# A change to a kernel

A Trainium2 kernel in raw Bass. Each change is traced through the code before it is run; then its result is given, and at the end why.

## The inputs

From the reference program:

~~~python
kernel_name = 'mk_recurrent_d4_jaxref_r8_b26b24'
~~~

The reference program's inputs, by name, type and shape:

~~~text
L0_attn_x: float32 [8, 512, 128]
L0_attn_norm_w: float32 [128]
L0_attn_in_proj_w: float32 [128, 512]
L0_attn_conv_w: float32 [256, 4]
L0_attn_conv_b: float32 [256]
L0_attn_x_proj_w: float32 [256, 40]
L0_attn_dt_proj_w: float32 [8, 256]
L0_attn_dt_proj_b: float32 [256]
L0_attn_A_log: float32 [256, 16]
L0_attn_D: float32 [256]
L0_attn_out_proj_w: float32 [256, 128]
L0_ffn_Wqkv: float32 [6, 128, 3072]
L0_ffn_q_scale: float32 [6, 64]
L0_ffn_k_scale: float32 [6, 64]
L0_ffn_Wo: float32 [6, 1024, 128]
L0_ffn_ln_g: float32 [6, 128]
L0_ffn_ln_b: float32 [6, 128]
L0_ffn_W1: float32 [6, 128, 682]
L0_ffn_b1: float32 [6, 682]
L0_ffn_W2: float32 [6, 341, 128]
L0_ffn_b2: float32 [6, 128]
L1_attn_Wq: float32 [1024, 128]
L1_attn_Wk: float32 [1024, 128]
L1_attn_Wv: float32 [1024, 128]
L1_attn_Wlr: float32 [32, 128]
L1_attn_Wbeta: float32 [32, 128]
L1_attn_Wo: float32 [128, 1024]
L1_attn_W_in_init: float32 [1, 64, 16, 64]
L1_attn_W_out_init: float32 [1, 64, 16, 64]
L1_ffn_wqkv: float32 [2, 128, 1536]
L1_ffn_q_scale: float32 [2, 64]
L1_ffn_k_scale: float32 [2, 64]
L1_ffn_wo: float32 [2, 512, 128]
L1_ffn_ln_g: float32 [2, 128]
L1_ffn_ln_b: float32 [2, 128]
L1_ffn_w1: float32 [2, 128, 682]
L1_ffn_b1: float32 [2, 682]
L1_ffn_w2: float32 [2, 341, 128]
L1_ffn_b2: float32 [2, 128]
L2_attn_gamma: float32 [128]
L2_attn_beta: float32 [128]
L2_attn_W_in: float32 [128, 512]
L2_attn_conv_w: float32 [256, 4]
L2_attn_conv_b: float32 [256]
L2_attn_W_x: float32 [256, 40]
L2_attn_W_dt: float32 [8, 256]
L2_attn_b_dt: float32 [256]
L2_attn_A_log: float32 [256, 16]
L2_attn_D_skip: float32 [256]
L2_attn_W_out: float32 [256, 128]
L2_ffn_router_w: float32 [128, 64]
L2_ffn_gate_w: float32 [64, 128, 64]
L2_ffn_up_w: float32 [64, 128, 64]
L2_ffn_down_w: float32 [64, 64, 128]
L2_ffn_shared_gate_w: float32 [128, 64]
L2_ffn_shared_up_w: float32 [128, 64]
L2_ffn_shared_down_w: float32 [64, 128]
L3_attn_Wk: float32 [128, 128]
L3_attn_bk: float32 [128]
L3_attn_Wv: float32 [128, 128]
L3_attn_bv: float32 [128]
L3_attn_ln_g: float32 [128]
L3_attn_ln_b: float32 [128]
L3_attn_Wo: float32 [128, 128]
L3_attn_bo: float32 [128]
L3_ffn_Wr: float32 [128, 8]
L3_ffn_br: float32 [8]
L3_ffn_W_up: float32 [4, 128, 341]
L3_ffn_b_up: float32 [4, 341]
L3_ffn_W_down: float32 [8, 341, 128]
L3_ffn_b_down: float32 [8, 128]
~~~

## The kernel

This version passes the check below. Parts that the changes do not touch are left out, as marked.

~~~python
from contextlib import ExitStack, contextmanager
import numpy as np
import concourse.bass as bass
from concourse import mybir
F32 = mybir.dt.float32
BF16 = mybir.dt.bfloat16
I32 = mybir.dt.int32
ALU = mybir.AluOpType
ACT = mybir.ActivationFunctionType
AX = mybir.AxisListType
P = 128
C = 128
BATCH, SEQ = 8, 512
TT = SEQ // P
NT = BATCH * TT
EPS = 1e-5
DH = 64
# ... lines 18 to 21 left out
def furthest(*waits):
    last = {}
    for w in waits:
        n = w[0].name
        if n not in last or w.offset > last[n].offset:
            last[n] = w
    return list(last.values())
class Count:
    def __init__(self, sem, keys, past=None):
        self.sem, self.keys, self.past = sem, list(keys), past
        self.per = len(self.keys)
        self.index = {k: i for i, k in enumerate(self.keys)}
        assert len(self.index) == self.per
    def __call__(self, it, key, back=0):
        if self.past and (key not in self.index or self.per + self.index[key] < back):
# ... lines 37 to 41 left out
        wait = Wait((self.sem, it * self.per + offset))
        wait.offset = offset
        return wait
class Banks:
    def __init__(self, sem, name, tensors, keys, past=None):
# ... lines 47 to 50 left out
        self.full = [Count(sem(f"{name}{i}_full"), keys[i::n], past) for i in range(n)]
        self.empty = [Count(sem(f"{name}{i}_empty"), keys[i::n], past) for i in range(n)]
    def at(self, key):
        return self.tensors[self.where[key]]
    def free(self, it, key):
        return self.empty[self.where[key]](it, key, 1)
    def written(self, it, key, ago=0):
        s = self.full[self.where.get(key, 0)]
        return s(it, key, ago * s.per)
    def read(self, it, key, ago=0):
        s = self.empty[self.where.get(key, 0)]
        return s(it, key, ago * s.per)
    def last_in_banks(self, keys):
        last = {}
# ... lines 65 to 70 left out
    def all_read(self, it, keys, ago=0):
        return [self.read(it, k, ago) for k in self.last_in_banks(keys)]
    def all_written(self, it, keys, ago=0):
# ... lines 74 to 76 left out
    def empty_of(self, key):
        return self.empty[self.where[key]].sem
class Room:
# ... lines 80 to 84 left out
    def sb(self, name, shape, dt=F32):
        return self.ctx.enter_context(self.nc.sbuf_tensor(f"{self.name}_{name}", shape, dt))
    def ps(self, name, shape, dt=F32):
        return self.ctx.enter_context(self.nc.psum_tensor(f"{self.name}_{name}", shape, dt))
    def sem(self, name):
        s = self.ctx.enter_context(self.nc.semaphore(f"{self.name}_{name}"))
        self.sems.append(s)
        return s
    def count(self, name, keys):
        s = Count(self.sem(name), keys, self.past)
        self.counts.append(s)
        return s
# ... lines 97 to 115 left out
def spread(ap, dim, n):
    shape = list(ap.shape)
    shape.insert(dim, n)
    return ap.unsqueeze(dim).broadcast_to(shape)
# ... lines 120 to 132 left out
def rotary_constants(window):
# ... lines 134 to 139 left out
    scale = np.power(base[None, :], ((t - f(SEQ // 2)) / f(window // 2))[:, None]).astype(f)
    cos, sin = np.cos(freqs).astype(f), np.sin(freqs).astype(f)
    full = lambda a, b: np.concatenate([a, b], 1)
    tabs = [full(cos, cos) * full(scale, scale), full(-sin, sin) * full(scale, scale),
            full(cos, cos) / full(scale, scale), full(-sin, sin) / full(scale, scale)]
    tabs = np.stack(tabs, 0).reshape(4, TT, P, DH)
# ... lines 146 to 155 stand in the diff
    full = np.zeros(a.shape[:-2] + (n * p, a.shape[-1]), a.dtype)
    full[..., :a.shape[-2], :] = a
    full = full.reshape(a.shape[:-2] + (n, p, a.shape[-1]))
    return np.ascontiguousarray(np.moveaxis(full, -3, -2))
def lay_out_attention(inputs, prefix, names):
    get = {k: np.asarray(inputs[f"{prefix}_{v}"]) for k, v in names.items()}
    depth, hid2 = get["b1"].shape
    b1 = by_partition(get["b1"].reshape(depth, 2, hid2 // 2, 1))
# ... lines 164 to 173 left out
def lay_out_mamba(inputs, prefix, names):
# ... lines 175 to 177 left out
    shift = get["shift"].reshape(model, 1) if "shift" in get else np.zeros_like(gain)
# ... lines 179 to 196 left out
def lay_out_ttt(inputs):
    get = lambda n: np.asarray(inputs[f"L1_attn_{n}"])
    cont = np.ascontiguousarray
    H, N = 16, 64
    win, wout = get("W_in_init")[0], get("W_out_init")[0]
    pairs = lambda a: cont(a.reshape(N, H // 2, 2, N))
# ... lines 203 to 211 left out
def lay_out_moe(inputs):
    get = lambda n: np.asarray(inputs[f"L2_ffn_{n}"])
    cont = np.ascontiguousarray
    E, I = 64, 64
# ... lines 216 to 227 left out
def lay_out_quat(inputs):
# ... lines 229 to 231 left out
    rows = np.concatenate([by_comp(get("bk")), by_comp(get("bv")), get("bo")]).reshape(1, 3 * C)
    position = np.arange(1, SEQ + 1).astype(np.float32)
    return {"wk": cont(by_comp(get("Wk")).T), "wv": cont(by_comp(get("Wv")).T), "wo": by_comp(cont(get("Wo").T)),
            "rows": cont(rows), "ln": cont(np.stack([by_comp(get("ln_g")), by_comp(get("ln_b"))], 1)),
            "isq": cont((1.0 / np.sqrt(position)).astype(np.float32).reshape(TT, P).T)}
def local_attention_net(nc, g, name, heads, window, depth, w):
# ... lines 238 to 244 stand in the diff
    def early(tt):
        return [("proj", tt, "q", 0), ("proj", tt, "k", 0)]
    def turns_of(tt, chunks):
        return [("turn", tt, what, c) for c in chunks for what in "qk"]
    def late(tt):
        steps = []
        for c in range(1, n_chunks):
            steps += [("proj", tt, "q", c), ("proj", tt, "k", c)]
            if c == 1:
# ... lines 254 to 269 stand in the diff
        for i, s in enumerate(a):
            out.append(s)
            upto = (i + 1) * len(b) // len(a)
            out += b[done:upto]
# ... lines 274 to 280 stand in the diff
    gates, ups = FEED[4:4 + nhc], FEED[4 + nhc:]
    SIDE = [merged(late(1) + early(2) + last_turns(1), FEED[:2]),
            merged(late(2) + early(3) + last_turns(2), FEED[2:4]),
# ... lines 284 to 307 stand in the diff
        n = lag(step) - lag(other) + sequences
        assert 0 <= n <= 1
        return n
    def sequence(step, b):
        return b if lag(step) == 0 else (b - lag(step)) % BATCH
    CHUNKS = [s for s in MAIN if s[0] == "proj" and s[2] != "v"]
# ... lines 314 to 320 stand in the diff
        wo = r.sb("wo", [P, pairs, C])
        w1 = r.sb("w1", [P, 2 * hid])
        w2 = r.sb("w2", [P, nhc, C])
        b1 = r.sb("b1", [P, 2, nhc])
        b2 = r.sb("b2", [P, C])
        ln = r.sb("ln", [P, 2])
# ... lines 327 to 333 stand in the diff
        qs = r.sb("qs", [P, QN, 8, DH])
        sq = r.sb("sq", [P, QN, 8, DH])
        m1 = r.sb("m1", [P, 2, 8, DH])
        m2 = r.sb("m2", [P, 2, 8, DH])
# ... lines 338 to 353 stand in the diff
        rstd = r.sb("rstd", [P, TT])
        xn = r.sb("xn", [P, TT, C])
        hnT = r.sb("hnT", [P, SEQ])
        gate = r.sb("gate", [P, nhc, SEQ])
        hh = r.sb("hh", [P, nhc, SEQ])
        y = r.sb("y", [P, TT, C])
# ... lines 360 to 375 stand in the diff
            loaded = r.sem("loaded")
            qkv_ready = r.sem("qkv_ready")
            wo_ready = r.sem("wo_ready")
            feed_ready = r.sem("feed_ready")
            zeroed = r.sem("zeroed")
            table_ready = r.sem("table_ready")
            passed = r.sem("passed")
# ... lines 383 to 398 stand in the diff
            xn_ready = r.count("xn_ready", fed)
            x2_ready = r.count("x2_ready", fed)
            FEED_DMAS = 5
            last_v = n_chunks - 1
# ... lines 403 to 412 left out
            def _(e):
                r.give_credit(e)
                def load_qkv(one, *sem):
                    e.dma_start(wqkv[:], w["wqkv"][one].rearrange("o c n -> c (o n)")).then_inc(qkv_ready, 16)
                    e.dma_start(scales[:], w["scales"][one].broadcast_to([P, 2 * DH])).then_inc(qkv_ready, 16)
                if STEPS is BEFORE:
                    e.dma_start(rope[:], w["rope"]).then_inc(loaded, 16)
                    e.dma_start(mask[:], w["mask"]).then_inc(loaded, 16)
                    e.dma_start(ln[:], w["ln"][0:1].rearrange("o p a -> p (o a)")).then_inc(loaded, 16)
                    load_qkv(slice(0, 1))
                    e.wait_ge(loaded, 48)
# ... lines 424 to 435 stand in the diff
                    e.dma_start(w2[:], flat(w["w2"][one])).then_inc(feed_ready, 16)
# ... lines 437 to 442 stand in the diff
                    load_qkv(bass.ds((l + 1) % depth, 1))
# ... lines 444 to 455 stand in the diff
                        kind = step[0]
                        if kind == "fetch":
                            e.wait_ge(*x2_ready(it, ("down",), x2_ready.per))
                            e.wait_ge(*ring.written(it, ("shift",), 1))
                            e.sem_inc(passed, 1)
                            e.tensor_copy(xb[:, 1:, :],
                                          g.f[:, bass.ds(sequence(step, b) * TT, TT), :]).then_inc(xb_ready.sem, 1)
                        elif kind == "layer" and last:
                            e.wait_ge(table_ready, 1 if l is None else l + 1)
                            e.sem_inc(passed, 1)
                        elif kind == "proj" and step[2] != "v":
# ... lines 467 to 478 left out
                            turn = ("turn",) + CHUNKS[q - QN][1:]
# ... lines 480 to 488 left out
            def _(e):
                def body(e, it, b, l, last):
                    for step in STEPS:
                        kind = step[0]
                        if kind == "shift":
                            for done in ring.all_written(it, [s for s in uses if s[0] == "proj" and s[1] == TT - 1]):
                                e.wait_ge(*done)
                            e.wait_ge(*ring.written(it, step))
                            e.activation(hT[:], ring.at(step)[:], ACT.Copy).then_inc(ring.empty_of(step), 1)
                        elif kind == "proj" and step[2] != "v":
                            s = CHUNKS.index(step) % QN
                            e.wait_ge(*normed(it, step, QN))
                            e.wait_ge(*ring.written(it, step))
                            e.activation(sq[:, s], ring.at(step)[:], ACT.Square)
                            e.activation(qs[:, s], ring.at(step)[:], ACT.Copy).then_inc(ring.empty_of(step), 1)
# ... lines 504 to 559 stand in the diff
                            e.activation(hnT[:], ring.at(step)[:], ACT.Identity, bias=ln[:, 1:2],
                                         scale=ln[:, 0:1]).then_inc(ring.empty_of(step), 1)
                        elif kind == "gate":
                            c = step[1]
                            n = hid_chunks[c][1]
                            e.wait_ge(*ring.read(it, ("up", c), 1))
                            e.wait_ge(*ring.written(it, step))
                            e.activation(gate[0:n, c], ring.at(step)[0:n], ACT.Gelu,
                                         bias=b1[0:n, 1, c:c + 1]).then_inc(ring.empty_of(step), 1)
                        elif kind == "end":
                            e.wait_ge(feed_ready, (l + 1) * (16 * FEED_DMAS))
                            e.sem_inc(passed, 1)
# ... lines 572 to 577 stand in the diff
                        if kind == "layer" and last:
                            if l is None:
                                e.wait_ge(loaded, 48)
                            e.wait_ge(qkv_ready, 32 if l is None else (l + 1) * 32)
                            e.wait_ge(*normed(it, ("proj", TT - 1, "k", n_chunks - 1)))
# ... lines 583 to 592 left out
                        elif kind == "proj" and step[2] != "v":
# ... lines 594 to 598 left out
                            e.wait_ge(*ring.read(it, step))
                            e.wait_ge(*normed(it, step, 2))
                            src = qs[:, CHUNKS.index(step) % QN]
                            e.tensor_tensor(m2[:, s, :, 0:h2], src[:, :, h2:DH], spread(sin[:, 0:h2], 1, 8), ALU.mult)
                            e.tensor_tensor(m2[:, s, :, h2:DH], src[:, :, 0:h2], spread(sin[:, h2:DH], 1, 8), ALU.mult)
# ... lines 604 to 656 stand in the diff
                                e.wait_ge(*xb_ready(it, ("fetch",), 1))
                            e.wait_ge(*ring.written(it, step))
                            e.tensor_tensor(tile, ring.at(step)[:, 0:C], tile, ALU.add).then_inc(ring.empty_of(step), 1)
                        elif kind == "fshift":
                            e.wait_ge(*ring.written(it, ("fturn",), 1))
                            e.wait_ge(*ring.written(it, step))
                            e.tensor_copy(xn[:], ring.at(step).rearrange("p (t c) -> p t c", t=TT)).then_inc(ring.empty_of(step), 1)
# ... lines 664 to 692 left out
                        elif kind == "end":
                            e.wait_ge(feed_ready, (l + 1) * (16 * FEED_DMAS))
                            e.sem_inc(passed, 1)
                go_round(e, body)
            @block.tensor
            def _(e):
# ... lines 699 to 705 stand in the diff
                            if l is None:
                                e.wait_ge(zeroed, 1)
                            e.wait_ge(*xb_ready(it, ("fetch",)))
                            for tt in range(TT):
                                cols = slice(tt * P, tt * P + P)
# ... lines 711 to 713 left out
                            a.then_inc(full, 1)
                        elif kind == "proj":
# ... lines 716 to 719 left out
                            col = "qkv".index(what) * inner + 512 * c
                            e.wait_ge(*ring.read(it, ("shift",), ago(step, ("shift",))))
                            e.matmul(bank[:], hT[:, tt * P:tt * P + P], wqkv[:, col:col + 512],
                                     start=True, stop=True).then_inc(full, 1)
                        elif kind == "turn":
                            _, tt, what, c = step
                            chunk = ("proj",) + step[1:]
                            q = CHUNKS.index(chunk)
                            e.wait_ge(*normed(it, chunk, normed.per * ago(step, chunk)))
                            for j in range(4):
# ... lines 730 to 790 stand in the diff
                        elif kind == "fshift":
                            for done in furthest(*[ring.read(it, ("out", tt), ago(step, ("out", tt))) for tt in range(TT)]):
                                e.wait_ge(*done)
# ... lines 794 to 823 left out
        for part, steps in (("before", BEFORE), ("main", MAIN), ("after", AFTER)):
            with stage(nc, f"{name}_{part}") as r:
                programs(r, steps)
def mamba_net(nc, g, name, w, center, residual):
    inner, states, rank, taps = 256, 16, 8, 4
    D2 = inner // P
    rows = rank + 2 * states
    INS = [("in", c) for c in range(2 * D2)]
    RING = [("turn",)] + INS + [("dbc",)] + [("dt", d) for d in range(D2)]
# ... lines 833 to 836 left out
    def merged(a, b):
        out, done = [], 0
        for i, s in enumerate(a):
# ... lines 840 to 842 left out
            done = upto
        return out
    with stage(nc, name) as r:
# ... lines 846 to 878 left out
        ring = r.banks("ring", [r.ps("ring0", [P, 512]), r.ps("ring1", [P, 512])], RING)
# ... lines 880 to 885 left out
        passed = r.sem("passed")
# ... lines 887 to 907 left out
        def sequences(e, front, back):
            def both(b, par):
# ... lines 910 to 964 left out
        def _(e):
# ... lines 966 to 971 left out
            def front(b, par, kind, key=None):
# ... lines 973 to 984 left out
                elif kind == "in":
# ... lines 986 to 988 left out
                    if d == 0:
                        for c in range(D2):
                            e.wait_ge(*convolved(b, c))
                            e.activation(uc[:, par, c], conv[:, c], ACT.Silu,
                                         bias=cols[:, c, taps:taps + 1]).then_inc(activated.sem, 1)
# ... lines 994 to 1095 left out
        def _(e):
            e.wait_ge(loaded, 16 * (N_DMA - 1))
            def front(b, par, kind, key=None):
# ... lines 1099 to 1101 left out
                bank, full = ring.at(step), ring.full_of(step)
# ... lines 1103 to 1148 left out
def ttt_net(nc, g, name, w):
    H, CH = 16, 64
    HP, NCHUNK, SP2 = H // 2, SEQ // CH, BATCH // 2
    LR_BASE, WD_BASE = 0.001, 0.9
    with ExitStack() as shared:
        sb = lambda n, shape: shared.enter_context(nc.sbuf_tensor(f"{name}_{n}", shape, F32))
# ... lines 1155 to 1157 left out
        with stage(nc, name + "p") as r:
# ... lines 1159 to 1162 left out
            rows = r.sb("rows", [4 * H, 2 * H, 64])
# ... lines 1164 to 1236 left out
        F = [(what, j) for what in ("qT", "kT", "vT", "kn", "vn") for j in range(2)]
        Z = [(what, j) for what in ("zq", "zk") for j in range(2)]
        B = [(what, j) for what in ("pn", "oT", "a", "gout", "goutT", "gin") for j in range(2)] + [("out", 0)]
        STEP = range(SP2)
        keys = [(0, k) for k in F + Z] + [(SP2 - 1, k) for k in B]
        for i in range(1, SP2):
            keys += [(i, k) for k in F + Z] + [(i - 1, k) for k in B]
        with stage(nc, name) as r:
# ... lines 1245 to 1247 left out
            wo = r.sb("wo", [P, HP, C])
# ... lines 1249 to 1252 left out
            qT = r.sb("qT", [P, 2, HP, 2, CH])
            kT = r.sb("kT", [P, 2, HP, 2, CH])
# ... lines 1255 to 1262 left out
            oT = r.sb("oT", [P, HP, 2 * CH])
            pa = r.sb("pa", [P, 2, HP, 64])
            sums = r.sb("sums", [P, 2, HP])
# ... lines 1266 to 1268 left out
            ring = r.banks("ring", [r.ps(f"ring{i}", [P, 512]) for i in range(NB)], keys)
# ... lines 1270 to 1272 left out
            exped = r.count("exped", [(i, q) for i in STEP for q in "qk"])
# ... lines 1274 to 1280 left out
            passed = r.sem("passed")
# ... lines 1282 to 1294 left out
            def steps(e, front, back):
# ... lines 1296 to 1519 left out
            def _(e):
# ... lines 1521 to 1525 left out
                def front(c, i, k):
                    what, j = k
                    par = i % 2
                    bank, full = ring.at((i, k)), ring.full_of((i, k))
                    need = [free(c, i, k)]
                    if what in ("qT", "kT", "vT"):
# ... lines 1532 to 1534 left out
                        for q in range(4):
                            col = (4 * j + q) * P
# ... lines 1537 to 1613 left out
def moe_net(nc, g, name, w):
    E, I, G, TG, K, CAP, SCALE = 64, 64, 8, 4, 8, 64, 2.5
    EG, NP = E // G, E // 2
    RING = [("turn",), ("logits",), ("pos",), ("wturn",)]
# ... lines 1618 to 1621 left out
    with stage(nc, name) as r:
# ... lines 1623 to 1632 left out
        score = r.sb("score", [P, TT, E])
        groups = r.sb("groups", [P, TT, 16])
        best = r.sb("best", [P, TT, 8])
        out_groups = r.sb("out_groups", [P, TT, 8])
        rest = r.sb("rest", [P, TT, 16])
# ... lines 1638 to 1650 left out
        ring = r.banks("ring", [r.ps(f"ring{i}", [P, 512]) for i in range(NB)], RING)
        acc = r.ps("acc", [P, 512])
        JS = list(range(NP + 1))
        loaded = r.sem("loaded")
        zeroed = r.sem("zeroed")
        passed = r.sem("passed")
# ... lines 1657 to 1661 left out
        down = r.count("down", JS)
# ... lines 1663 to 1860 left out
        sb = lambda n, shape: shared.enter_context(nc.sbuf_tensor(f"{name}_{n}", shape, F32))
        keys = sb("keys", [P, NT, C])
# ... lines 1863 to 1867 left out
        wo = sb("wo", [P, C])
        rows = sb("rows", [P, 3, C])
# ... lines 1870 to 1878 left out
            ring = r.banks("ring", [r.ps(f"ring{i}", [P, 512]) for i in range(3)], ["turn", "k", "v"])
# ... lines 1880 to 1988 left out
            ring = r.banks("ring", [r.ps(f"ring{i}", [P, 512]) for i in range(2)], ["turn", "out"])
            passed = r.sem("passed")
# ... lines 1991 to 2059 left out
def route_net(nc, g, name, w):
    E, NGRP, F = 8, 4, 341
# ... lines 2062 to 2065 left out
        sb = lambda n, shape, dt=F32: shared.enter_context(nc.sbuf_tensor(f"{name}_{n}", shape, dt))
# ... lines 2067 to 2155 left out
            before = r.sb("before", [P, E, NT])
# ... lines 2157 to 2231 left out
            xb = r.sb("xb", [P, SEQ])
# ... lines 2233 to 2236 left out
            ring = r.banks("ring", [r.ps(f"ring{i}", [P, 512]) for i in range(NB)], USES)
            passed = r.sem("passed")
# ... lines 2239 to 2346 left out
        xb = r.sb("xb", [P, 2, TT, C])
# ... lines 2348 to 2443 left out
        g.ident, g.down1, g.last1 = const["ident"], const["down1"], const["last1"]
        g.ones, g.before, g.upto = const["ones"], const["before"], const["upto"]
        g.ident_bf = ctx.enter_context(nc.sbuf_tensor("ident_bf", [P, P], BF16))
# ... lines 2447 to 2479 left out
        return nc.dram_tensor(name, a.shape, mybir.dt.from_np(a.dtype), kind="ExternalInput").ap()
# ... lines 2481 to 2490 left out
    for net, window in (("L0_ffn", 32), ("L1_ffn", 64)):
# ... lines 2492 to 2500 left out
~~~

## The check

Each version is built for the chip and then run in the instruction-level simulator with its race detector on. The run must end, and the outputs must be finite and agree with the reference within bounds. A version can fail by a data race, a semaphore race, a deadlock, NaN or inf, wrong values, a read of memory that it has not written, or a refusal by the build. The simulator fills memory that was never written with NaN and refuses most reads of bytes that still belong to an earlier tile.

## Change 1, to the kernel above

~~~diff
--- before.py
+++ after.py
@@ -146,10 +146,11 @@
     return np.ascontiguousarray(tabs.transpose(2, 0, 1, 3)).astype(f)
 def window_mask(window):
     i = np.arange(P)[:, None]
-    j = np.arange(-window, P)[None, :]
-    seen = (j <= i) & (j >= i - window)
-    both = np.stack([seen & (j >= 0), seen], 1)
-    both = np.concatenate([both[:, :, window:], both[:, :, :window], both], 2)
+    c = np.arange(P)[None, :]
+    own = (c <= i) & (c >= i - window)
+    before = c >= i + P - window
+    both = np.stack([own, own | before], 1)
+    both = np.concatenate([both, both], 2)
     return np.where(both, 0.0, MASKED).astype(mybir.dt.np(BF16))
 def by_partition(a, p=P):
     n = -(-a.shape[-2] // p)
@@ -238,7 +239,7 @@
     inner = heads * DH
     n_chunks = inner // 512
     pairs = heads // 2
-    keys = window + P
+    groups = pairs // 2
     hid = w["w1"].shape[2] // 2
     hid_chunks = [(o, min(P, hid - o)) for o in range(0, hid, P)]
     nhc = len(hid_chunks)
@@ -254,16 +255,21 @@
                 steps += turns_of(tt, [0])
         return steps + [("proj", tt, "v", c) for c in range(n_chunks)]
     def last_turns(tt):
-        return turns_of(tt, range(1 if n_chunks > 1 else 0, n_chunks)) + [("kcarry", tt)]
+        return turns_of(tt, range(1 if n_chunks > 1 else 0, n_chunks))
     def attend_steps(tt):
-        steps = [("score", tt, 0), ("score", tt, 1)]
-        for j in range(pairs):
-            steps.append(("flip", tt, j))
-            if j + 2 < pairs:
-                steps.append(("score", tt, j + 2))
-            if j:
-                steps.append(("value", tt, j - 1))
-        steps.append(("value", tt, pairs - 1))
+        steps = [("score", tt, 0), ("score", tt, 1), ("norm", tt, 0)]
+        for u in range(groups):
+            steps.append(("flip", tt, u))
+            if u + 2 < groups:
+                steps.append(("score", tt, u + 2))
+            if u + 1 < groups:
+                steps.append(("norm", tt, u + 1))
+            if u > 1:
+                steps.append(("ocopy", tt, u - 2))
+            steps.append(("unflip", tt, u))
+            if u:
+                steps.append(("value", tt, u - 1))
+        steps += [("ocopy", tt, groups - 2), ("value", tt, groups - 1)]
         return steps
     def merged(a, b):
         out, done = [], 0
@@ -274,7 +280,7 @@
             done = upto
         return out
     def finish_steps(tt):
-        return [("oturn", tt, u) for u in range(pairs // 4)] + [("out", tt)]
+        return [("ocopy", tt, groups - 1), ("out", tt)]
     START = [("layer",), ("shift",)]
     FEED = ([("fshift",), ("rstd",), ("xn",), ("fturn",)] + [("gate", c) for c in range(nhc)] + [("up", c) for c in range(nhc)] +
             [("down",)])
@@ -284,24 +290,23 @@
             [("fetch",)] + late(3)[:-1] + gates + late(3)[-1:] + START + early(0) + last_turns(3),
             merged(late(0) + early(1) + last_turns(0), ups)]
     DELAY = 2
-    MAIN, TAIL = [], pairs // 2 if n_chunks > 1 else 0
+    MAIN, TAIL = [], 4 if n_chunks > 1 else 0
     for tt in range(TT):
-        first, rest = attend_steps(tt)[:3], attend_steps(tt)[3:]
+        first, rest = attend_steps(tt)[:4], attend_steps(tt)[4:]
         turns = finish_steps((tt - 1) % TT)
         MAIN += first[:2] + turns[:-1] + first[2:] + rest[:1] + turns[-1:] + merged(rest[1:len(rest) - TAIL], SIDE[tt]) + rest[len(rest) - TAIL:]
-        MAIN.append(("vcarry", (tt + 1) % TT))
     if TAIL:
         for tt in range(1, TT):
             for j in range(2):
                 MAIN.remove(("score", tt, j))
-                MAIN.insert(MAIN.index(("value", tt - 1, pairs - 2 + j)), ("score", tt, j))
+                MAIN.insert(MAIN.index(("value", tt - 1, groups - 2 + j)), ("score", tt, j))
     MAIN.append(("end",))
-    BEFORE = [("fetch",)] + START + early(0) + late(0) + early(1) + last_turns(0) + [("vcarry", 0)]
+    BEFORE = [("fetch",)] + START + early(0) + late(0) + early(1) + last_turns(0)
     AFTER = finish_steps(TT - 1) + FEED
     def lag(step):
-        if step[0] in ("fetch", "layer", "shift") or step[0] in ("proj", "turn", "kcarry", "vcarry") and step[1] == 0 or step in early(1):
+        if step[0] in ("fetch", "layer", "shift") or step[0] in ("proj", "turn") and step[1] == 0 or step in early(1):
             return -1
-        if step[0] in ("oturn", "out") and step[1] == TT - 1 or step in FEED:
+        if step in finish_steps(TT - 1) or step in FEED:
             return 1
         return 0
     def ago(step, other, sequences=0):
@@ -314,7 +319,7 @@
     def later(steps, n):
         place = [i + (n + 0.5 if s in CHUNKS else 0) for i, s in enumerate(steps)]
         return [steps[i] for i in sorted(range(len(steps)), key=lambda i: place[i])]
-    RING = ("shift", "proj", "turn", "oturn", "out", "fshift", "fturn", "gate", "up", "down")
+    RING = ("shift", "proj", "turn", "out", "fshift", "fturn", "gate", "up", "down")
     with ExitStack() as ctx:
         r = Room(nc, ctx, name)
         wqkv = r.sb("wqkv", [P, 3 * inner])
@@ -327,7 +332,7 @@
         scales = r.sb("scales", [P, 2 * DH])
         rope = r.sb("rope", [P, 4, TT, DH])
         table = r.sb("table", [P, 4, TT, DH])
-        mask = r.sb("mask", [P, 2, 2 * keys], BF16)
+        mask = r.sb("mask", [P, 2, 2 * P], BF16)
         xb = r.sb("xb", [P, TT + 1, C])
         hT = r.sb("hT", [P, SEQ])
         QN = 4
@@ -338,16 +343,14 @@
         ssq = r.sb("ssq", [P, 2, 8])
         rn = r.sb("rn", [P, 2, 8])
         qn = r.sb("qn", [P, QN, 8, DH])
-        qT = r.sb("qT", [P, 2, 2, pairs, P])
-        kT = r.sb("kT", [P, 2, pairs, window + P + window])
-        vb = r.sb("vb", [P, 2, heads, DH + 1])
-        vprev = r.sb("vprev", [P, 2, heads, DH + 1])
-        nmx = r.sb("nmx", [P, 2, 2])
-        prob = r.sb("prob", [P, 2, 2 * keys])
-        pT = r.sb("pT", [P, 2, 2, P])
-        pTprev = r.sb("pTprev", [P, 2, P])
-        rec = r.sb("rec", [P, 4])
-        o_sb = r.sb("o_sb", [P, heads, DH])
+        qT = r.sb("qT", [P, 2, pairs, P])
+        kT = r.sb("kT", [P, TT, pairs, P])
+        vb = r.sb("vb", [P, 2, heads, DH])
+        vmix = r.sb("vmix", [P, 2, heads, DH])
+        nmx = r.sb("nmx", [P, 2, 2, 2])
+        prob = r.sb("prob", [P, 2, 2, 2, P])
+        sums = r.sb("sums", [P, 2, 2, 2])
+        pT = r.sb("pT", [P, 2, 2, 2, P])
         oT = r.sb("oT", [P, pairs, P])
         stats = r.sb("stats", [P, TT, 6])
         mv = r.sb("mv", [P, TT, 2])
@@ -360,16 +363,16 @@
         eps = r.sb("eps", [P, TT])
         half = r.sb("half", [P, TT * 8])
         ring_ps = [r.ps("ring0", [P, 512]), r.ps("ring1", [P, 512])]
-        s_ps = r.ps("scores", [P, 2, 512])
-        pt_ps = r.ps("pt", [P, 2, 4, P])
-        o_ps = r.ps("o", [P, 2, 512])
+        s_ps = r.ps("scores", [P, 2, 2, 4, P])
+        pt_ps = r.ps("pt", [P, 2, 2, P])
+        o_ps = r.ps("o", [P, 4, P])
         def programs(r, STEPS):
             main = STEPS is MAIN
             if main and len([s for s in STEPS if s[0] in RING]) % 2:
                 raise ValueError("an odd number of uses")
             uses = [s for s in STEPS if s[0] in RING]
             QK = [s for s in STEPS if s[0] == "proj" and s[2] != "v"]
-            PAIRS = [s[1:] for s in MAIN if s[0] == "value"] if main else []
+            GROUPS = [s[1:] for s in MAIN if s[0] == "value"] if main else []
             if not main:
                 r.past = r.sem("past")
             ring = r.banks("ring", ring_ps, uses)
@@ -383,16 +386,18 @@
             xb_ready = r.count("xb_ready", [s for s in STEPS if s[0] == "fetch"])
             rotated = r.count("rotated", QK)
             normed = r.count("normed", QK)
-            kcarried = r.count("kcarried", [s for s in STEPS if s[0] == "kcarry"])
-            vcarried = r.count("vcarried", [s for s in STEPS if s[0] == "vcarry"])
-            scored = r.count("scored", PAIRS)
-            maxed = r.count("maxed", PAIRS)
-            exped = r.count("exped", PAIRS)
-            flipped = r.count("flipped", PAIRS)
-            unflipped = [r.count(f"unflipped_{who}", [k for k in PAIRS if k[1] % 2 == s])
+            scored = r.count("scored", GROUPS)
+            maxed = r.count("maxed", GROUPS)
+            exped = r.count("exped", GROUPS)
+            scaled = r.count("scaled", GROUPS)
+            flipped = r.count("flipped", GROUPS)
+            unflipped = [r.count(f"unflipped_{who}", [k for k in GROUPS if k[1] % 2 == s])
                          for s, who in enumerate(("dve", "act"))]
-            valued = r.count("valued", PAIRS)
-            o_ready = r.count("o_ready", [(tt, j) for tt, j in PAIRS if j % 2])
+            valued = r.count("valued", GROUPS)
+            ocopied = r.count("ocopied", [s for s in STEPS if s[0] == "ocopy"])
+            mixed = r.sem("mixed")
+            def mixed_by(it, tt):
+                return (mixed, it * (32 * (TT - 1)) + 32 * tt)
             fed = [s for s in STEPS if s == ("down",)]
             varied = r.count("varied", fed)
             rstd_ready = r.count("rstd_ready", fed)
@@ -424,12 +429,26 @@
                 if not main:
                     return
                 flat = lambda t: t.rearrange("o p a b -> p (o a) b")
+                def mix(it):
+                    for tt in range(1, TT):
+                        own, before = tt % 2, 1 - tt % 2
+                        for done in ring.all_read(it, [s for s in uses if s[:3] == ("proj", tt, "v")]):
+                            e.wait_ge(*done)
+                            e.sem_inc(passed, 1)
+                        for done in ring.all_read(it, [s for s in uses if s[:3] == ("proj", tt - 1, "v")], 0 if tt > 1 else 1):
+                            e.wait_ge(*done)
+                            e.sem_inc(passed, 1)
+                        e.wait_ge(*valued(it, ((tt - 2) % TT, groups - 1), len(GROUPS) if tt == 1 else 0))
+                        e.sem_inc(passed, 1)
+                        e.dma_start(vmix[0:window, own], vb[0:window, own]).then_inc(mixed, 16)
+                        e.dma_start(vmix[P - window:P, own], vb[P - window:P, before]).then_inc(mixed, 16)
                 with e.Fori(0, depth) as l:
                     one = bass.ds(l, 1)
                     first, last = l * BATCH, l * BATCH + BATCH - 1
                     e.wait_ge(*ring.written(first, ("out", TT - 1)))
                     e.sem_inc(passed, 1)
                     e.dma_start(wo[:], flat(w["wo"][one])).then_inc(wo_ready, 16)
+                    mix(first)
                     e.wait_ge(*x2_ready(first, ("down",)))
                     e.sem_inc(passed, 1)
                     e.dma_start(w1[:], w["w1"][one].rearrange("o c n -> c (o n)")).then_inc(feed_ready, 16)
@@ -437,6 +456,9 @@
                     e.dma_start(b1[:], flat(w["b1"][one])).then_inc(feed_ready, 16)
                     e.dma_start(b2[:], w["b2"][one].broadcast_to([P, C])).then_inc(feed_ready, 16)
                     e.dma_start(ln[:], w["ln"][one].rearrange("o p a -> p (o a)")).then_inc(feed_ready, 16)
+                    with e.Fori(1, BATCH - 1) as b:
+                        mix(first + b)
+                    mix(last)
                     for done in ring.all_written(last, [s for s in uses if s[0] == "proj" and s[1] == TT - 1]):
                         e.wait_ge(*done)
                         e.sem_inc(passed, 1)
@@ -444,12 +466,10 @@
             @block.gpsimd
             def _(e):
                 if STEPS is BEFORE:
-                    for t in (xb[:, 0, :], qT[:], kT[:], vb[:], vprev[:], w1[:], w2[:], b1[:], b2[:], wo[:], o_sb[:]):
+                    for t in (xb[:, 0, :], vmix[:], oT[:], w1[:], w2[:], b1[:], b2[:], wo[:]):
                         e.memset(t, 0.0)
                     e.memset(half[:], -0.5)
                     e.memset(eps[:], EPS)
-                    e.drain()
-                    e.memset(vb[:, :, :, DH:DH + 1], 1.0)
                     e.drain().then_inc(zeroed, 1)
                 def body(e, it, b, l, last):
                     for step in STEPS:
@@ -504,56 +524,39 @@
                         elif kind == "proj":
                             tt, c = step[1], step[3]
                             if c == 0:
-                                e.wait_ge(*valued(it, ((tt - 2) % TT, pairs - 1), len(PAIRS) if tt == 1 else 0))
-                                e.wait_ge(*vcarried(it, ("vcarry", tt), 2))
+                                e.wait_ge(*valued(it, ((tt - 2) % TT, groups - 1), len(GROUPS) if tt == 1 else 0))
+                                if main and tt != 1:
+                                    e.wait_ge(*mixed_by(it, (tt - 1) % TT))
                             e.wait_ge(*ring.written(it, step))
-                            e.activation(vb[:, tt % 2, 8 * c:8 * c + 8, 0:DH],
+                            e.activation(vb[:, tt % 2, 8 * c:8 * c + 8, :],
                                          ring.at(step).rearrange("p (h d) -> p h d", h=8), ACT.Copy).then_inc(ring.empty_of(step), 1)
                         elif kind == "turn" and step[2] == "q":
                             tt, c = step[1], step[3]
                             e.wait_ge(*ring.written(it, step))
-                            for h in range(2):
-                                rows = slice(h * DH, h * DH + DH)
-                                a = e.activation(qT[rows, tt % 2, h, 4 * c:4 * c + 4, :],
-                                                 ring.at(step)[rows].rearrange("p (h d) -> p h d", h=4), ACT.Copy)
-                            a.then_inc(ring.empty_of(step), 1)
+                            e.activation(qT[:, tt % 2, 4 * c:4 * c + 4, :],
+                                         ring.at(step).rearrange("p (h d) -> p h d", h=4), ACT.Copy).then_inc(ring.empty_of(step), 1)
                         elif kind == "score":
                             key = step[1:]
                             s = key[1] % 2
                             e.wait_ge(*flipped(it, key, 2))
                             e.wait_ge(*maxed(it, key))
-                            for h in range(2):
-                                a = e.activation(prob[:, s, h * keys:(h + 1) * keys], s_ps[:, s, h * keys:(h + 1) * keys], ACT.Exp,
-                                                 bias=nmx[:, s, h:h + 1])
+                            for j in range(2):
+                                for h in range(2):
+                                    a = e.activation(prob[:, s, j, h], s_ps[:, s, h, j], ACT.Exp, bias=nmx[:, s, h, j:j + 1],
+                                                     accum_out=sums[:, s, j, h:h + 1])
                             a.then_inc(exped.sem, 1)
-                        elif kind == "flip":
+                        elif kind == "unflip" and step[2] % 2:
                             key = step[1:]
                             s = key[1] % 2
-                            if s == 0:
-                                continue
                             e.wait_ge(*valued(it, key, 2))
                             e.wait_ge(*flipped(it, key))
-                            e.activation(pTprev[0:2 * window, s], pt_ps[0:2 * window, s, 2], ACT.Copy)
-                            e.activation(pT[:, s], pt_ps[:, s, 0:2], ACT.Copy).then_inc(unflipped[1].sem, 1)
-                        elif kind == "kcarry":
-                            tt = step[1]
-                            if tt == TT - 1:
-                                e.drain().then_inc(kcarried.sem, 1)
-                                continue
-                            p, q = tt % 2, 1 - tt % 2
-                            for done in ring.all_read(it, [s for s in uses if s[:3] == ("turn", tt, "k")]):
-                                e.wait_ge(*done)
-                            e.wait_ge(*scored(it, ((tt - 1) % TT, pairs - 1)))
-                            e.activation(kT[:, q, :, 0:window], kT[:, p, :, P:P + window], ACT.Copy)
-                            e.activation(kT[:, q, :, keys:keys + window], kT[:, p, :, P:P + window],
-                                         ACT.Copy).then_inc(kcarried.sem, 1)
-                        elif kind == "oturn":
+                            e.activation(pT[:, s], pt_ps[:], ACT.Copy).then_inc(unflipped[1].sem, 1)
+                        elif kind == "ocopy":
                             tt, u = step[1:]
                             before = ("out", (tt - 1) % TT)
                             e.wait_ge(*ring.written(it, before, ago(step, before, 0 if tt else 1)))
-                            e.wait_ge(*ring.written(it, step))
-                            e.activation(oT[:, 4 * u:4 * u + 4, :],
-                                         ring.at(step).rearrange("p (h d) -> p h d", h=4), ACT.Copy).then_inc(ring.empty_of(step), 1)
+                            e.wait_ge(*valued(it, (tt, u), len(GROUPS) * lag(step)))
+                            e.activation(oT[:, 2 * u:2 * u + 2, :], o_ps[:, 0:2], ACT.Copy).then_inc(ocopied.sem, 1)
                         elif kind == "fturn":
                             e.wait_ge(*ring.written(it, ("up", nhc - 1), 1))
                             e.wait_ge(*ring.written(it, step))
@@ -572,6 +575,8 @@
                 go_round(e, body)
             @block.vector
             def _(e):
+                if STEPS is BEFORE:
+                    e.memset(o_ps[:], 0.0)
                 def body(e, it, b, l, last):
                     for step in later(STEPS, DELAY):
                         kind = step[0]
@@ -604,53 +609,30 @@
                             e.tensor_reduce(ssq[:, s], sq[:, CHUNKS.index(step) % QN], AX.X, ALU.add).then_inc(rotated.sem, 1)
                         elif kind == "turn" and step[2] == "k":
                             tt, c = step[1], step[3]
-                            e.wait_ge(*kcarried(it, ("kcarry", tt), 2))
                             e.wait_ge(*ring.written(it, step))
-                            e.tensor_copy(kT[:, tt % 2, 4 * c:4 * c + 4, window:keys],
+                            e.tensor_copy(kT[:, tt, 4 * c:4 * c + 4, :],
                                           ring.at(step).rearrange("p (h d) -> p h d", h=4)).then_inc(ring.empty_of(step), 1)
                         elif kind == "score":
                             key = step[1:]
                             s = key[1] % 2
                             e.wait_ge(*exped(it, key, 2))
                             e.wait_ge(*scored(it, key))
-                            e.tensor_reduce(nmx[:, s], s_ps[:, s, 0:2 * keys].rearrange("p (h k) -> p h k", h=2), AX.X, ALU.max,
-                                            negate=True).then_inc(maxed.sem, 1)
-                        elif kind == "flip":
+                            e.tensor_reduce(nmx[:, s], s_ps[:, s, :, 0:2], AX.X, ALU.max, negate=True).then_inc(maxed.sem, 1)
+                        elif kind == "norm":
                             key = step[1:]
                             s = key[1] % 2
-                            if s == 1:
-                                continue
+                            e.wait_ge(*exped(it, key))
+                            rec = sums[:, s].rearrange("p j h -> p (j h)")
+                            tile = prob[:, s].rearrange("p j h k -> p (j h) k")
+                            e.reciprocal(rec, rec)
+                            e.drain()
+                            e.tensor_tensor(tile, tile, spread(rec, 2, P), ALU.mult).then_inc(scaled.sem, 1)
+                        elif kind == "unflip" and step[2] % 2 == 0:
+                            key = step[1:]
+                            s = key[1] % 2
                             e.wait_ge(*valued(it, key, 2))
                             e.wait_ge(*flipped(it, key))
-                            e.tensor_copy(pTprev[0:2 * window, s], pt_ps[0:2 * window, s, 2])
-                            e.tensor_copy(pT[:, s], pt_ps[:, s, 0:2]).then_inc(unflipped[0].sem, 1)
-                        elif kind == "value" and step[2] % 2:
-                            tt, j = step[1:]
-                            e.wait_ge(*valued(it, (tt, j)))
-                            if j == 1:
-                                prev = ("oturn", (tt - 1) % TT, pairs // 4 - 1)
-                                e.wait_ge(*ring.written(it, prev))
-                                if pairs > 4:
-                                    e.wait_ge(*ring.written(it, ("oturn", (tt - 1) % TT, 0)))
-                            o = o_ps[:, (j // 2) % 2, 0:4 * (DH + 1)].rearrange("p (h d) -> p h d", h=4)
-                            e.reciprocal(rec[:], o[:, :, DH])
-                            e.drain()
-                            e.tensor_tensor(o_sb[:, 2 * j - 2:2 * j + 2, :], o[:, :, 0:DH], spread(rec[:], 2, DH),
-                                            ALU.mult).then_inc(o_ready.sem, 1)
-                            e.drain()
-                        elif kind == "vcarry":
-                            tt = step[1]
-                            if tt == TT - 1:
-                                e.drain().then_inc(vcarried.sem, 1)
-                                continue
-                            for done in ring.all_read(it, [s for s in uses if s[:3] == ("proj", tt, "v")]):
-                                e.wait_ge(*done)
-                            e.wait_ge(*valued(it, ((tt - 1) % TT, pairs - 1)))
-                            for h in range(2):
-                                rows = slice(h * window, h * window + window)
-                                a = e.tensor_copy(vprev[rows, 1 - tt % 2].rearrange("p (j h) d -> p j h d", h=2)[:, :, h],
-                                                  vb[P - window:P, tt % 2].rearrange("p (j h) d -> p j h d", h=2)[:, :, h])
-                            a.then_inc(vcarried.sem, 1)
+                            e.tensor_copy(pT[:, s], pt_ps[:]).then_inc(unflipped[0].sem, 1)
                         elif kind == "out":
                             tile = g.f[:, bass.ds(sequence(step, b) * TT + step[1], 1), :].rearrange("p o c -> p (o c)")
                             if step[1] == 0:
@@ -699,7 +681,7 @@
                 def body(e, it, b, l, last):
                     for step in STEPS:
                         kind = step[0]
-                        if kind in ("shift", "proj", "turn", "oturn", "out", "fshift", "fturn", "gate", "up", "down"):
+                        if kind in RING:
                             e.wait_ge(*ring.free(it, step))
                             bank, full = ring.at(step), ring.full_of(step)
                         if kind == "shift":
@@ -730,61 +712,67 @@
                                 a = e.transpose(bank[:, j * P:j * P + P], qn[:, q % QN, 2 * j:2 * j + 2, :], g.ident[:])
                             a.then_inc(full, 1)
                         elif kind == "score":
-                            _, tt, j = step
-                            s = j % 2
-                            if j == 0:
-                                needed = [u for u in uses if u[0] in ("proj", "turn") and u[1] == tt]
-                                for done in furthest(*[ring.read(it, u, ago(step, u)) for u in needed]):
+                            _, tt, u = step
+                            s = u % 2
+                            if u == 0:
+                                needed = [k for k in uses if k[0] in ("proj", "turn") and k[1] == tt]
+                                for done in furthest(*[ring.read(it, k, ago(step, k)) for k in needed]):
                                     e.wait_ge(*done)
+                            e.wait_ge(*exped(it, (tt, u), 2))
+                            for h in range(2):
+                                e.matmul(s_ps[:, s, h, 0:2], g.ident_bf[:], mask[:, min(tt, 1), :], start=True, stop=False)
+                            for j in range(2):
+                                q, k = qT[:, tt % 2, 2 * u + j], kT[:, tt, 2 * u + j]
+                                halves = [slice(h * DH, h * DH + DH) for h in range(2)]
+                                for h, rows in enumerate(halves):
+                                    e.matmul(s_ps[DH:P, s, h, j, DH - window:P], q[rows, DH:P], k[rows, DH - window:P],
+                                             start=False, stop=j == 1)
+                                for h, rows in enumerate(halves):
+                                    a = e.matmul(s_ps[0:DH, s, h, j, 0:DH], q[rows, 0:DH], k[rows, 0:DH],
+                                                 start=False, stop=j == 1 and tt == 0)
                                 if tt:
-                                    before = ("kcarry", tt - 1)
-                                    e.wait_ge(*kcarried(it, before, kcarried.per * ago(step, before)))
-                            e.wait_ge(*exped(it, (tt, j), 2))
-                            e.matmul(s_ps[:, s, 0:2 * keys], g.ident_bf[:], mask[:, min(tt, 1), :], start=True, stop=False)
-                            for h in range(2):
-                                a = e.matmul(s_ps[:, s, h * keys:(h + 1) * keys], qT[:, tt % 2, h, j, :],
-                                             kT[:, tt % 2, j, (1 - h) * window:(1 - h) * window + keys],
-                                             start=False, stop=h == 1)
+                                    k = kT[:, tt - 1, 2 * u + j]
+                                    for h, rows in enumerate(halves):
+                                        a = e.matmul(s_ps[0:DH, s, h, j, P - window:P], q[rows, 0:DH], k[rows, P - window:P],
+                                                     start=False, stop=j == 1)
                             a.then_inc(scored.sem, 1)
                         elif kind == "flip":
                             key = step[1:]
                             s = key[1] % 2
-                            e.wait_ge(*exped(it, key))
-                            e.wait_ge(*unflipped[s](it, key, 1))
-                            for h in range(2):
-                                own = h * (P + 2 * window)
-                                e.transpose(pt_ps[:, s, h], prob[:, s, own:own + P], g.ident[:])
-                            a = e.transpose(pt_ps[0:2 * window, s, 2], prob[:, s, P:P + 2 * window], g.ident[:])
+                            e.wait_ge(*scaled(it, key))
+                            tt, u = key
+                            if u:
+                                e.wait_ge(*unflipped[1 - s](it, (tt, u - 1)))
+                            else:
+                                e.wait_ge(*unflipped[1](it, ((tt - 1) % TT, groups - 1), 0 if tt else unflipped[1].per))
+                            for j in range(2):
+                                for h in range(2):
+                                    a = e.transpose(pt_ps[:, j, h], prob[:, s, j, h], g.ident[:])
                             a.then_inc(flipped.sem, 1)
                         elif kind == "value":
-                            _, tt, j = step
-                            s = j % 2
-                            if j == 0 and tt:
-                                before = ("vcarry", tt - 1)
-                                e.wait_ge(*vcarried(it, before, vcarried.per * ago(step, before)))
-                            e.wait_ge(*unflipped[s](it, (tt, j)))
-                            if j % 2 == 0:
-                                e.wait_ge(*o_ready(it, (tt, j + 1), 2))
-                            for h in range(2):
-                                col = (2 * (j % 2) + h) * (DH + 1)
-                                out = o_ps[:, (j // 2) % 2, col:col + DH + 1]
-                                e.matmul(out, pT[:, s, h], vb[:, tt % 2, 2 * j + h, :], start=True, stop=False)
-                                a = e.matmul(out, pTprev[0:2 * window, s], vprev[0:2 * window, tt % 2, 2 * j + h, :],
-                                             start=False, stop=True)
+                            _, tt, u = step
+                            s, par = u % 2, tt % 2
+                            if u == 0 and tt:
+                                e.wait_ge(*mixed_by(it, tt))
+                            copy = ("ocopy", tt, u)
+                            e.wait_ge(*ocopied(it, copy, 1 - ocopied.per * lag(copy)))
+                            e.wait_ge(*unflipped[s](it, (tt, u)))
+                            for j in range(2):
+                                o = [o_ps[h * DH:h * DH + DH, j] for h in range(2)]
+                                cut = window if tt else 0
+                                for h in range(2):
+                                    a = e.matmul(o[h][:, cut:P], vb[:, par, 2 * (2 * u + j) + h, :], pT[:, s, j, h, cut:P],
+                                                 start=True, stop=True)
+                                if tt:
+                                    for h in range(2):
+                                        a = e.matmul(o[h][:, 0:cut], vmix[:, par, 2 * (2 * u + j) + h, :], pT[:, s, j, h, 0:cut],
+                                                     start=True, stop=True)
                             a.then_inc(valued.sem, 1)
-                        elif kind == "oturn":
-                            _, tt, u = step
-                            e.wait_ge(*o_ready(it, (tt, 4 * u + 3), o_ready.per * lag(step)))
-                            for j in range(4):
-                                h = 2 * (4 * u + j)
-                                a = e.transpose(bank[:, j * P:j * P + P], o_sb[:, h:h + 2, :], g.ident[:])
-                            a.then_inc(full, 1)
                         elif kind == "out":
                             tt = step[1]
                             if tt == 0:
                                 e.wait_ge(wo_ready, (l + 1) * 16)
-                            for done in ring.all_read(it, [("oturn", tt, u) for u in range(pairs // 4)]):
-                                e.wait_ge(*done)
+                            e.wait_ge(*ocopied(it, ("ocopy", tt, groups - 1)))
                             for j in range(pairs):
                                 a = e.matmul(bank[:, 0:C], oT[:, j, :], wo[:, j, :], start=j == 0, stop=j == pairs - 1)
                             a.then_inc(full, 1)
~~~

### Trace

Step 1. Hunks in order.
- `window_mask`: mask shape becomes [P, 2, 256], with own and previous-tile keys sharing 128 columns.
- `groups = pairs // 2` replaces `keys`.
- Step lists: `kcarry`, `vcarry`, `oturn` go; `norm`, `unflip`, `ocopy` come; `TAIL` is 4; `lag` and `RING` follow.
- Buffers: `qT`, `kT` (one slot per tile), `vb`, `vmix`, `nmx`, `prob`, `sums`, `pT` reshaped or new; `pTprev`, `vprev`, `rec`, `o_sb` go.
- PSUM: `s_ps` 4 banks, `pt_ps` 1, `o_ps` 1.
- Counts: `scaled`, `ocopied`, semaphore `mixed` added; carry counts and `o_ready` removed.
- Sync queue: `mix` DMAs fill `vmix`.
- GpSimd memsets change; VectorE zeroes `o_ps` in BEFORE.
- ScalarE, VectorE and TensorE bodies follow.

Step 2. Does the shared-column mask mean the same attention? For window 32, `own` is i-32 <= c <= i and `before` is c >= i+96, so only i <= 31 reaches back. For window 64, `before` is c >= i+64, so i <= 63. The two sets never overlap. TensorE adds own scores to rows 64..127 at columns `DH - window:P`, to rows 0..63 at 0..63, and previous scores to rows 0..63 at `P - window:P`. Row 64 with window 32 needs 32..64, which is covered. Columns left out hold only the mask. Tile 0 uses `mask[:, 0]`, with no previous keys. Each row sees itself, so its sum is not zero.

Step 3. PSUM. `s_ps` is 2*2*4*128*4 = 8192 bytes, 4 banks; `pt_ps` and `o_ps` are 2048 bytes each; the ring has two banks: 8 in all. SBUF shrinks at 8 pairs: `qT` falls from 16384 to 8192 bytes, `o_sb` and `vprev` go, and `vmix` adds 8192.

Step 4. Can score matmuls clear or collide? The mask matmul with `start=True` covers blocks `0:2`, 256 columns, of bank (s, h) in all quadrants; later ones use `start=False`, so they add. Row tile h always writes bank h. The Trainium skill's PSUM page warns of different row tiles sharing one bank at once; here `s_ps[..., s, h, ...]` keeps them apart. The values write `o_ps[h*DH:...]`, different column tiles and quadrants, which that page allows; each has `start=True, stop=True` and nothing later accumulates. K=64 operands start at partitions 0 or 64, outputs likewise: legal positions.

Step 5. Softmax path for group (tt, u), s = u % 2. VectorE's max writes `nmx[:, s]` ordered h, j, and the exponent reads `nmx[:, s, h, j:j+1]`: matched. `sums` and `prob` are indexed j, h on both sides. ScalarE rewrites them after `flipped(it, key, 2)`, which follows `scaled`, which follows the multiply. Between `reciprocal` and that multiply stands `e.drain()`. Flip waits on `scaled`. Nothing reads early.

Step 6. One `pt_ps` bank: for u=2, flip waits `unflipped[1]` of u=1; for u=0, `unflipped[1]` of group groups-1, which is odd as groups is 2 or 4. At tt=0 the back count is one iteration. `pT[:, s]` is guarded by `valued(it, key, 2)`. Closed for both evacuating engines.

Step 7. `o_ps` has one buffer. With groups 4, `ocopied` has 16 keys per iteration: index 0 is ("ocopy",3,3), index 1 ("ocopy",0,0). Assuming the usual count of index+1-back past the opening credit, value (0,0) waits for it*16+1 past the credit, the preceding copy. A middle value, (1,0) with index 5, waits for it*16+5 past the credit. Value (3,3) uses back 1-16 = -15 and waits for it*16+16 past the credit, the copy of (3,2). The body of `Count.__call__` that forms the offset is left out, and a negative back is new in `local_attention_net`; nothing printed rejects it.

Step 8. The first trip: ("ocopy",3,groups-1) at it=0 has `valued` with a full back count and passes at once. Does it read unwritten PSUM? `e.memset(o_ps[:], 0.0)` in BEFORE wrote all 512 columns in fp32. `oT` and `wo` are zeroed by GpSimd, so the spurious out adds zero. The stage boundary code is left out.

Step 9. `oT` reuse: ocopy(0,0) waits out(3) of this iteration (`ago` 0-1+1 = 0); ocopy(3,last) waits out(2), `ago` 1. Out waits the last ocopy of its tile. In AFTER, `valued` and out(2) are absent keys and take the past path, and `ocopied` holds one key.

Step 10. `vmix` semaphore, 96 per iteration. mix(1) copies own `vb[1]` after proj(1,v) reads, and `vb[0]` after proj(0,v) with ago 1, as that ran in the previous iteration. It waits value(3,last) of the previous iteration before replacing `vmix[1]`. mix(2) waits value(0,last); mix(3) waits value(1,last), the true last reader of `vmix[1]`.

Can increments of two mixes meet one wait? The DMA page warns of partial counts from two transfers in flight. mix(2) needs proj(2,v) copied by ScalarE, which first waits `mixed_by(it, 1)`, 32 past the base. mix(3) likewise follows 64. The next mix(1) follows proj(1,v), which waits value(3,last), after TensorE's `mixed_by(it, 3)`. So only one mix is in flight, and each wait asks for both full increments.

Step 11. Overwriting `vb`: tile 2 replaces tile 0, read by mix(1), wait 32; tile 3 replaces tile 1, read by mixes 1 and 2, wait 64; tile 0 replaces tile 2, read by mixes 2 and 3, wait 96. Tile 1 skips the wait, covered by value(3,last). For window 32, `vmix` rows 32..95 stay zero from the memset, and their probabilities are zero; queries below `cut` need own keys below window only.

Step 12. Could the sync queue block the ring of waits? `wo` is loaded before mix(first), so out(0) proceeds. mix(3) of the last sequence needs proj(3,v) and value(1,last), both before START in `SIDE[2]`; only then comes `load_qkv`, on which the layer step waits. mix(first) precedes the wait for `down`, which lies in `SIDE[3]`. No circle forms.

Step 13. `kcarried` removed: who protects `kT` and `qT`? The write of `kT[:, 0]` follows the turn in `SIDE[3]`, while its readers are scores of tiles 0 and 1; the turn's `ring.written` comes later on TensorE, and the tensor engine page states matmuls complete in program order. `qT` parity is reused two tiles later, with the same closure. Early scores at `TAIL` 4 sit before value(tt-1,2) and value(tt-1,3), after all of `SIDE`, and flips 2 and 3 that their exponents need come earlier still.

Step 14. DVE's delayed rotations: `norm` and `unflip` inside the two-place delay wait on scores and flips earlier in the list; turns stand further from their own projections. Ring uses lose a multiple of four, so evenness stays.

Step 15. No fault is found in the printed lines. The riskiest new access is the `vmix` DMA reading `vb` while ScalarE refills it; `e.wait_ge(*mixed_by(it, (tt - 1) % TT))` closes it. Residual doubt lies in the negative back count and operand shapes at build. The forecast is a pass.

Verdict before the run: it passes the check (chance of passing: 77 in 100).

### Result

The version passed the check. It also gave the right result on a Trainium2 chip.

## Why change 1 passed

A near version failed with a data race:

~~~text
PsumBankConflict: PSUM bank conflict (core 0): DVE READ(L0f_scores) and the earlier PE WRITE(L0f_scores) both use PSUM bank 2, partitions 0-31, and nothing orders them: the earlier instruction is PE instruction #719 and engine DVE is only synchronized with PE instructions through #718.
Prior Instruction I-6927 :  PE Matmult wait:S[L0f_main_exped]>=R[PE_tmp_6924] out=[dt.float32@L0f_scores_set+256:[[1024, 128], [1, 256]]] in=[dt.bfloat16@L0f_mask_set:[[512, 128], [1, 256]], dt.bfloat16@ident_bf_set:[[128, 128], [1, 128]]] start_tensor_calc=True stop_tensor_calc=False tile_size=(128, 128) tile_position=(0, 0) 
[cut]
~~~

From that version to this one (the hunks that bear on the fault; 11 others are left out):

~~~diff
--- before.py
+++ after.py
@@ -363,7 +364,7 @@
         half = r.sb("half", [P, TT * 8])
         ring_ps = [r.ps("ring0", [P, 512]), r.ps("ring1", [P, 512])]
-        s_ps = r.ps("scores", [P, 2, 2, 2, P])
-        pt_ps = r.ps("pt", [P, 2, 2, 2, P])
-        o_ps = r.ps("o", [P, 2, 4, P])
+        s_ps = r.ps("scores", [P, 2, 2, 4, P])
+        pt_ps = r.ps("pt", [P, 2, 2, P])
+        o_ps = r.ps("o", [P, 4, P])
         def programs(r, STEPS):
             main = STEPS is MAIN
@@ -542,5 +543,5 @@
                             for j in range(2):
                                 for h in range(2):
-                                    a = e.activation(prob[:, s, j, h], s_ps[:, h, s, j], ACT.Exp, bias=nmx[:, s, h, j:j + 1],
+                                    a = e.activation(prob[:, s, j, h], s_ps[:, s, h, j], ACT.Exp, bias=nmx[:, s, h, j:j + 1],
                                                      accum_out=sums[:, s, j, h:h + 1])
                             a.then_inc(exped.sem, 1)
@@ -615,5 +618,5 @@
                             e.wait_ge(*exped(it, key, 2))
                             e.wait_ge(*scored(it, key))
-                            e.tensor_reduce(nmx[:, s], s_ps[:, :, s], AX.X, ALU.max, negate=True).then_inc(maxed.sem, 1)
+                            e.tensor_reduce(nmx[:, s], s_ps[:, s, :, 0:2], AX.X, ALU.max, negate=True).then_inc(maxed.sem, 1)
                         elif kind == "norm":
                             key = step[1:]
@@ -718,18 +721,18 @@
                             e.wait_ge(*exped(it, (tt, u), 2))
                             for h in range(2):
-                                e.matmul(s_ps[:, h, s], g.ident_bf[:], mask[:, min(tt, 1), :], start=True, stop=False)
+                                e.matmul(s_ps[:, s, h, 0:2], g.ident_bf[:], mask[:, min(tt, 1), :], start=True, stop=False)
                             for j in range(2):
                                 q, k = qT[:, tt % 2, 2 * u + j], kT[:, tt, 2 * u + j]
                                 halves = [slice(h * DH, h * DH + DH) for h in range(2)]
                                 for h, rows in enumerate(halves):
-                                    e.matmul(s_ps[DH:P, h, s, j, DH - window:P], q[rows, DH:P], k[rows, DH - window:P],
+                                    e.matmul(s_ps[DH:P, s, h, j, DH - window:P], q[rows, DH:P], k[rows, DH - window:P],
                                              start=False, stop=j == 1)
                                 for h, rows in enumerate(halves):
-                                    a = e.matmul(s_ps[0:DH, h, s, j, 0:DH], q[rows, 0:DH], k[rows, 0:DH],
+                                    a = e.matmul(s_ps[0:DH, s, h, j, 0:DH], q[rows, 0:DH], k[rows, 0:DH],
                                                  start=False, stop=j == 1 and tt == 0)
                                 if tt:
                                     k = kT[:, tt - 1, 2 * u + j]
                                     for h, rows in enumerate(halves):
-                                        a = e.matmul(s_ps[0:DH, h, s, j, P - window:P], q[rows, 0:DH], k[rows, P - window:P],
+                                        a = e.matmul(s_ps[0:DH, s, h, j, P - window:P], q[rows, 0:DH], k[rows, P - window:P],
                                                      start=False, stop=j == 1)
                             a.then_inc(scored.sem, 1)
~~~

The score banks are where it could most easily break: TensorE fills one slot while VectorE reduces the other. `s_ps = r.ps("scores", [P, 2, 2, 4, P])`, indexed `s, h`, gives each (s, h) 4*128*4 = 2048 bytes, a whole bank. Slot s+1 thus never shares a bank with slot s. Reuse of the same slot is held by `e.wait_ge(*exped(it, (tt, u), 2))`, since the exponent itself follows `maxed`.

The near version had `[P, 2, 2, 2, P]` indexed `h, s`, so bank h held both slots. The message's write, `L0f_scores_set+256` with 256 columns and row stride 1024, is h=0, s=1: the mask matmul, PE #719. The reader is DVE; its only printed read of scores is `e.tensor_reduce(nmx[:, s], s_ps[:, :, s], ...)`, likely for s=0. DVE had waited on `scored`, which reaches only PE #718, the previous group. The columns are disjoint; the bank is the same.

The deciding rule is in the message and on the skill's PSUM page: two engines on one bank and quadrant need an order, whatever the address. That page makes the near version a hazard on silicon too; its run on a chip is not shown.

The trace in hindsight. The forecast was right. Step 3's bank count and step 4's `start=True` per bank (s, h) came nearest, but no step asked whether VectorE's read of one score slot shares a bank with TensorE's write of the next. Steps 6 and 7 did close that question for `pt_ps` and `o_ps`.

Step 4 is false in "Row tile h always writes bank h": `s_ps[..., s, h, j, ...]` is bank 2s+h of the four, so h=0 uses 0 and 2. Its conclusion on row tiles stands.

Step 7 assumed the left-out offset formula and step 8 left the stage boundary open; the pass and the correct chip result show no fault from either in this program, but do not confirm the formula.

To carry over. When a change re-lays a double-buffered PSUM tensor, compute the bank of every slot in bytes and check that the slot one engine writes shares no bank and quadrant with the slot another engine still reads, even at disjoint columns.
